# A change to a kernel

A Trainium2 kernel in raw Bass. Each change is traced through the code before it is run; then its result is given, and at the end why.

## The inputs

The reference program's inputs, by name, type and shape:

~~~text
L0_attn_x: float32 [32, 256, 128]
L0_attn_Wqkv: float32 [384, 128]
L0_attn_bqkv: float32 [384]
L0_attn_Wproj: float32 [128, 128]
L0_attn_bproj: float32 [128]
L0_ffn_w_router: float32 [128, 8]
L0_ffn_wi: float32 [8, 128, 512]
L0_ffn_wo: float32 [8, 512, 128]
~~~

## The kernel

This version passes the check below. Parts that the changes do not touch are left out, as marked.

~~~python
from contextlib import ExitStack
import numpy as np
import concourse.bass as bass
from concourse import mybir
F32 = mybir.dt.float32
F16 = mybir.dt.float16
I32 = mybir.dt.int32
ALU = mybir.AluOpType
ACT = mybir.ActivationFunctionType
AX = mybir.AxisListType.X
P = 128
B, T, D, H = 32, 256, 128, 16
DH = D // H
NTOK = B * T
TILES = NTOK // P
PAIRS = B // 2
PT = 2 * T
TP = PT // P
G = 4
HG = H // G
TERMS = 3
KR_ROWS = TERMS * HG * DH
M_ROWS = KR_ROWS + HG
CH = 32
NCH = T // CH
NE, CAP, FF = 8, 64, 512
NGRP = 8
SLOTS = NE * NGRP * CAP
ROW = D + 4
XROW = ROW + 2
COPIES = 4
EPS = 1e-5
SCALE = float(DH) ** -0.5
MSCALE = 256.0
BIG = 32768.0
DUMP = NGRP * CAP
NOWHERE = 1.0e6
def constants():
# ... lines 39 to 41 left out
    rt = np.tile(rope.T, (H, 1))
# ... lines 43 to 48 left out
    f["order"] = np.tile(8.0 - np.arange(NE), (P, TILES))
    f["grp"] = np.tile(np.arange(TILES) // (TILES // NGRP) * CAP, (P, 1))
    f["tok"] = rows[:, None] + P * np.arange(TILES)[None, :]
    f["dump"] = NTOK + rows[:, None] + P * np.arange(DUMP // P)[None, :]
    f["slot_e"] = np.tile(np.arange(SLOTS // P) // (SLOTS // P // NE), (P, 1))
# ... lines 54 to 62 left out
    before = (rows[:, None] < rows[None, :]).astype(np.float16)
    q, r = np.arange(CH), np.arange(CH)
    kmask = np.where(q[None, :] > r[:, None], -BIG, 0.0)
    return {
# ... lines 67 to 70 left out
        "kmask": np.tile(kmask, (1, G * PT // CH)).astype(np.float16),
        "qhot": np.tile(np.eye(CH) * BIG, (1, G * NCH * HG)).astype(np.float16),
        "kones": np.stack([np.where(np.arange(HG)[:, None] == hh, MSCALE, 0.0) * np.ones((1, G * PT)) for hh in range(HG)]).astype(np.float16),
    }, at
def sweep(eng, body, start, loop_from, loop_to, end):
    for n in range(start, loop_from):
        body(n, n % 2, n // 2)
    with eng.Fori(0, (loop_to - loop_from) // 2) as it:
        for k in range(2):
            n0 = loop_from + k
            body(it * 2 + n0, n0 % 2, it + n0 // 2)
    for n in range(loop_to, end):
        body(n, n % 2, n // 2)
def within(n, lo, hi):
    return lo <= n < hi if isinstance(n, int) else True
def need(eng, sem, value):
    if not isinstance(value, int) or value > 0:
        eng.wait_ge(sem, value)
def hold(eng, sem, value, seen):
    if not isinstance(value, int):
        eng.wait_ge(sem, value)
        eng.sem_inc(seen, 1)
    elif value > 0:
        eng.wait_ge(sem, value)
def pair_of(view, n):
    return view[n] if isinstance(n, int) else view[bass.ds(n, 1)].rearrange("a p t d -> p (a t) d")
def attend_and_mix(nc, a, at):
    ctx = ExitStack()
    with ctx:
        def sb(name, shape, dt=F32):
            return ctx.enter_context(nc.sbuf_tensor(name, shape, dt))
        def sem(name):
            return ctx.enter_context(nc.semaphore(name))
        def sem2(name):
            return [sem(f"{name}{i}") for i in range(2)]
        qk_dram = nc.dram_tensor("qk_parts", (PAIRS, 4, P, PT), F16, kind="Internal").ap()
        m_dram = nc.dram_tensor("maxima", (2, 2, P, CH), F16, kind="Internal").ap()
        slot_dram = nc.dram_tensor("slot_rows", (SLOTS, ROW), F32, kind="Internal").ap()
        acc_dram = nc.dram_tensor("sum_rows", (NTOK + DUMP, D), F32, kind="Internal").ap()
        cf = sb("cf_sb", [P, a["cf"].shape[1]])
        def const(name):
            return cf[:, at[name][0]:at[name][1]]
        before = sb("before_sb", [P, P], F16)
        ones16 = sb("ones16", [P, P], F16)
# ... lines 115 to 123 left out
        b_all = sb("b_all", [P, D])
        xd = sb("xd", [P, TILES, XROW])
# ... lines 126 to 138 left out
        x_res = [shared[:, 6 * PT + PT * i:6 * PT + PT * (i + 1)].rearrange("p (t d) -> p t d", t=TP) for i in range(2)]
# ... lines 140 to 153 left out
        stage = [sb(f"stage{i}", [P, TP, XROW]) for i in range(2)]
        lg = sb("lg", [P, TILES, NE])
        PS = ctx.enter_context(nc.psum_tensor("PS", [P, 8 * 512], F32))
        def bank(k, n=1):
            return PS[:, 512 * k:512 * (k + n)]
# ... lines 159 to 163 left out
        xt_ps = sem("xt_ps"); xt_done = sem("xt_done")
# ... lines 165 to 168 left out
        r_dve = sem("route_dve"); r_exp = sem("route_exp"); r_hot = sem("route_hot"); r_ps = sem("route_ps")
        r_kept = sem("route_kept"); r_beside = sem("route_beside"); r_pool = sem("route_pool")
        routed = sem("routed")
# ... lines 172 to 174 left out
        xres_in = sem2("xres_in"); xres_done = sem("xres_done")
# ... lines 176 to 187 left out
        SPE = SLOTS // NE // P
# ... lines 189 to 198 left out
        def wide(t):
            return t.rearrange("p (t e) -> p t e", e=NE)
        def each(t):
            return t[:, :, None].to_broadcast([P, TILES, NE])
        e_lg, tmp = [x_in[k][:].rearrange("p t d -> p (t d)") for k in range(2)]
        hot32 = [xn[k][:].rearrange("p t d -> p (t d)") for k in range(2)]
        hot16 = [lg[:].bitcast(F16).rearrange("p t e -> p (t e)")[:, PT * k:PT * k + PT] for k in range(2)]
        queued = [xt[k][:] for k in range(2)]
        tile_room = [parts[k][:].bitcast(F32).rearrange("p j t -> p (j t)") for k in range(2)]
        ahead_in_tile = [tile_room[k][:, 0:PT] for k in range(2)]
        tile_total = [tile_room[k][:, PT:2 * PT] for k in range(2)]
        total, top0, top1, rank0, rank1, place, pos, over = [zero_tile[:, TILES * k:TILES * k + TILES] for k in range(8)]
        top, rank = [top0, top1], [rank0, rank1]
        block = ctx.enter_context(nc.Block())
        def task_view(t):
            b_, c = divmod(t, NCH)
            i = NCH - 1 - c // 2 if c % 2 == 0 else NCH // 2 - 1 - c // 2
            if i >= NCH // 2:
                return b_, i, bank(3, 2).rearrange("p (g t) -> p g t", g=G)
            return b_, i, bank(5).rearrange("p (g t) -> p g t", g=G)
        @block.sync
        def _(sp):
# ... lines 221 to 237 left out
            def norm(n, u, h):
                if within(n, 1, PAIRS - 1):
                    need(sp, xn_done, n * TP)
                    sp.dma_start(x_in[1 - u][:], pair_of(x_v, n + 1)).then_inc(x_loaded[1 - u], 16)
                if within(n, 0, PAIRS):
                    fill = slot_fill[:, None, :].to_broadcast([P, SLOTS // P // PAIRS, ROW])
                    sp.dma_start(pair_of(slot_v, n), fill).then_inc(s_slot0, 16)
                if within(n, 1, PAIRS + 1):
                    v = 1 - u
                    sp.wait_ge(xn_done, n * TP)
                    sp.dma_start(xd[:, bass.ds(n * TP - TP, TP), 0:D], xn[v][:]).then_inc(xd_copied[v], 16)
                if within(n, 3, PAIRS + 3):
                    v = 1 - u
                    sp.wait_ge(low_done, 2 * (n - 2))
                    sp.dma_start(qk_dram[bass.ds(n - 3, 1)].rearrange("a x p t -> p (a x) t"),
                                 parts[v][:]).then_inc(parts_stored[v], 16)
# ... lines 254 to 264 left out
            def part_rows(pair, part):
                return qk_dram[pair, part].rearrange("(g r) t -> r g t", g=G) if isinstance(pair, int) else \
                    qk_dram[bass.ds(pair, 1), part].rearrange("a (g r) t -> r (a g) t", g=G)
            Q_HI, Q_LO, K_HI, K_LO = range(4)
            def load_max_operands(n, v):
                for term, part in enumerate((Q_HI, Q_HI, Q_LO)):
                    sp.dma_start(qb[v][32 * term:32 * term + 32], part_rows(n, part)).then_inc(qb_loaded[v], 16)
                for term, part in enumerate((K_HI, K_LO, K_HI)):
                    sp.dma_start(kr[v][32 * term:32 * term + 32], part_rows(n, part)).then_inc(kr_loaded[v], 16)
            def load_main_operands(n, v):
                for term, part in enumerate((Q_HI, Q_HI, Q_LO)):
                    sp.dma_start(qm[v][32 * term:32 * term + 32], part_rows(n, part)).then_inc(qm_loaded[v], 16)
                for term, part in enumerate((K_HI, K_LO, K_HI)):
                    for hh in range(HG):
                        r0 = 32 * term + DH * hh
                        src = part_rows(n, part)[DH * hh:DH * hh + DH]
                        sp.dma_start(kp[v][hh][r0:r0 + DH], src).then_inc(kp_loaded[v], 16)
            sp.wait_ge(parts_stored[0], 16)
            sp.wait_ge(s_init, 16 * 12)
            load_max_operands(0, 0)
            for n in range(15, PAIRS + 3):
                norm(n, n % 2, n // 2)
            sp.wait_ge(parts_stored[0], 16 * PAIRS // 2)
            sp.wait_ge(parts_stored[1], 16 * PAIRS // 2)
            def attend(n, u, h):
                w = 1 - u
                if within(n, -1, PAIRS - 1):
                    need(sp, s1_ps, 8 * n)
                    load_main_operands(n + 1, w)
                if within(n, -1, PAIRS - 2):
                    hold(sp, qbd_done, 8 * (n + 1), seen_sp)
                    hold(sp, mx_ps, 16 * (n + 1), seen_sp)
                    load_max_operands(n + 2, u)
                if within(n, 0, PAIRS):
                    if isinstance(n, int) and n == 0:
                        sp.wait_ge(routed, 1)
                    need(sp, scattered[u], 128 * h)
                    sp.dma_start(stage[u][:], xd[:, bass.ds(n * TP, TP), :]).then_inc(stage_in[u], 16)
                    need(sp, sum_stored[u], 16 * h)
                    sp.dma_start(x_res[u], pair_of(x_v, n)).then_inc(xres_in[u], 16)
                if within(n, -1, PAIRS - 1):
                    for b_ in range(2):
                        sp.wait_ge(mt_done, 2 * (n + 1) + b_ + 1)
                        sp.dma_start(m_dram[w, b_], mxt[:, b_, :]).then_inc(m_out[b_], 16)
                        sp.wait_ge(m_out[b_], 16 * (n + 2))
                        sp.dma_start(qm[w][KR_ROWS:M_ROWS, :, b_ * T:(b_ + 1) * T],
                                     m_dram[w, b_].rearrange("(r g i) q -> r g (i q)", r=HG, g=G)).then_inc(m_in[b_], 16)
                if within(n, 1, PAIRS + 1):
                    sp.wait_ge(res_done, 2 * n)
                    sp.dma_start(pair_of(acc_v, n - 1), x_res[w]).then_inc(sum_stored[w], 16)
            sweep(sp, attend, -1, 1, 13, 17)
            def expert(e):
                u = e % 2
                if e == 0:
                    sp.wait_ge(scattered[0], 128 * PAIRS // 2)
                    sp.wait_ge(scattered[1], 128 * PAIRS // 2)
                    sp.wait_ge(res_done, 2 * PAIRS)
                if e >= 2:
                    sp.wait_ge(eo_ps, e - 1)
                    sp.wait_ge(eo_done, e - 1)
                sp.dma_start(sl[u][:, :, 0:ROW], slot_dram[e * SPE * P:(e + 1) * SPE * P, :]
                             .rearrange("(t p) d -> p t d", p=P)).then_inc(sl_in[u], 16)
                sp.dma_start(wi[u], a["wi"][e]).then_inc(we_in[u], 16)
                sp.dma_start(wo[u].rearrange("p (c d) -> p c d", c=FF // P), a["wo"][e].rearrange("(c p) d -> p c d", p=P)).then_inc(we_in[u], 16)
# ... lines 329 to 337 left out
        def _(pe):
# ... lines 339 to 344 left out
            def norm(n, u, h):
                w = 1 - u
                if within(n, 1, PAIRS + 1):
                    pe.wait_ge(xt_done, n)
                    need(pe, v_kept, 2 * (n - 1))
                    need(pe, lg_kept, 2 * (n - 1))
                    for t in range(TP):
                        c = t % 2 * (D + NE)
                        ins = nc.tensor.matmul(bank(4 + t // 2)[:, c:c + D + NE], xt[w][:, P * t:P * t + P], w_vr[:],
                                               start=True, stop=True)
                        if t % 2:
                            ins.then_inc(v_ps, 1)
                    for j in range(2):
                        need(pe, rot_done, 4 * (n - 2) + j + 1)
                        nc.tensor.matmul(bank(j), w_qk[:, j, :], xt[w][:], start=True, stop=True).then_inc(proj_ps, 1)
                if within(n, 0, PAIRS):
                    pe.wait_ge(xn_done, TP * (n + 1))
                    need(pe, xt_done, n - 1)
                    for t in range(TP):
                        ins = nc.tensor.transpose(bank(6 + u)[:, P * t:P * t + P], xn[u][:, t, :], ident)
                    ins.then_inc(xt_ps, 1)
                if within(n, 1, PAIRS + 1):
                    for j in range(2, 4):
                        need(pe, rot_done, 4 * (n - 2) + j + 1)
                        nc.tensor.matmul(bank(j), w_qk[:, j, :], xt[w][:], start=True, stop=True).then_inc(proj_ps, 1)
            sweep(pe, norm, 0, 2, 16, 17)
            pe.wait_ge(rot_done, 4 * PAIRS)
            pe.wait_ge(r_hot, 2)
            for k in range(2):
                nc.tensor.matmul(bank(k), before[:], hot16[k], start=True, stop=True)
                nc.tensor.matmul(bank(2 + k), ones16[:], hot16[k], start=True, stop=True).then_inc(r_ps, 1)
            pe.wait_ge(s_init, 16 * 12)
            pe.wait_ge(r_kept, 4)
            def max_task(n, v, t, loads):
                b_, i, view = task_view(t)
                if t % NCH == 0:
                    pe.wait_ge(qbd_done, 8 * n + 4 * (b_ + 1))
                if t == 0:
                    pe.wait_ge(kr_loaded[v], 48 * loads)
                need(pe, mx_done, 16 * n + t - 1)
                for g in range(G):
                    if i:
                        nc.tensor.matmul(view[:, g, 0:CH * i], qbd[b_][0:KR_ROWS, g, i].rearrange("p h q -> p (h q)"),
                                         kr[v][0:KR_ROWS, g, b_ * T:b_ * T + CH * i], start=True, stop=True)
                    ins = nc.tensor.matmul(view[:, g, CH * i:CH * i + CH], qbd[b_][:, g, i].rearrange("p h q -> p (h q)"),
                                           kr[v][:, g, b_ * T + CH * i:b_ * T + CH * i + CH], start=True, stop=True)
                ins.then_inc(mx_ps, 1)
            def attend(n, u, h):
                w = 1 - u
                loads = h + 1 if u == 0 else h + 2
                main, ahead, behind = within(n, 0, PAIRS), within(n, -1, PAIRS - 1), within(n, 1, PAIRS + 1)
                for k in range(2 * G):
                    b_, g = divmod(k, G)
                    if main:
                        if k == 0:
                            pe.wait_ge(qm_loaded[u], 48 * (h + 1))
                            pe.wait_ge(kp_loaded[u], 192 * (h + 1))
# ... lines 402 to 447 left out
                    if (k == 0 and behind) or (k > 0 and main):
# ... lines 449 to 451 left out
                        pe.wait_ge(p0_exp, m + 1)
                        pe.wait_ge(p1_exp, m + 1)
                        if pg == 0:
                            pe.wait_ge(vp_done[pb], 4 * (n + 1))
# ... lines 456 to 461 left out
                                ins = nc.tensor.matmul(dst, vp[pb][:, j, G * pg + hh, :], src, start=(pg == 0 and j == 0),
                                                       stop=(pg >= 2 and j == 1), skip_group_check=True)
                        ins.then_inc(pv_unit, 1)
            sweep(pe, attend, -1, 1, 13, 17)
            for e in range(NE):
                u = e % 2
                pe.wait_ge(sl_in[u], 16 * (e // 2 + 1))
                if e == 0:
                    pe.wait_ge(res_done, 2 * PAIRS)
                need(pe, st_done, e)
                for t in range(SPE):
# ... lines 473 to 488 left out
        def _(act):
            def norm(n, u, h):
                if within(n, 0, PAIRS):
                    act.wait_ge(mv_done, TP * (n + 1))
                    need(act, rstd_done, n)
                    if isinstance(n, int) and n == 0:
                        act.wait_ge(s_cf, 16)
                    nc.scalar.activation(dev[:], mv[:, :, 1], ACT.Sqrt, bias=const("eps")).then_inc(dev_done, 1)
                if within(n, 1, PAIRS + 1):
                    for s in range(2):
                        act.wait_ge(v_ps, 2 * (n - 1) + s + 1)
                        src = bank(4 + s)[:, 0:2 * (D + NE)].rearrange("p (t c) -> p t c", t=2)[:, :, 0:D]
                        nc.scalar.copy(v_all[:, bass.ds(n * TP - TP + 2 * s, 2), :], src).then_inc(v_kept, 1)
                if within(n, 0, PAIRS):
                    act.wait_ge(shift_done, n + 1)
                    if within(n, 2, 99):
                        need(act, xt_ps, n - 1)
                        act.wait_ge(xd_copied[u], 16 * h)
                    for t in range(TP):
                        nc.scalar.activation(xn[u][:, t, :], x_in[u][:, t, :], ACT.Identity, bias=shift[:, t:t + 1],
                                             scale=rstd[:, t:t + 1]).then_inc(xn_done, 1)
                    act.wait_ge(xt_ps, n + 1)
                    need(act, v_ps, 2 * (n - 1))
                    need(act, proj_ps, 4 * (n - 1))
                    nc.scalar.copy(xt[u][:], bank(6 + u)).then_inc(xt_done, 1)
                if within(n, 2, PAIRS + 2):
                    for s in range(2):
                        act.wait_ge(sum_done, 2 * (n - 2) + s + 1)
                        need(act, parts_stored[u], 16 * (h - 1) if True else 0) if within(n, 4, 99) else None
                        nc.scalar.copy(parts[u][:, 2 * s, :], rot[u][:, 2 * s, :]).then_inc(high_done, 1)
            for n in range(2):
                norm(n, n % 2, n // 2)
# ... lines 521 to 524 left out
                norm(it * 2 + 5, 1, it + 2)
            for n in range(16, 18):
                norm(n, n % 2, n // 2)
            act.wait_ge(r_dve, 2)
            nc.scalar.activation(e_lg, e_lg, ACT.Exp).then_inc(r_exp, 1)
            for k in range(2):
                act.wait_ge(parts_stored[k], 16 * PAIRS // 2)
            act.wait_ge(r_ps, 2)
            for k in range(2):
                nc.scalar.copy(tile_total[k], bank(2 + k)).then_inc(r_kept, 1)
                nc.scalar.copy(ahead_in_tile[k], bank(k)).then_inc(r_kept, 1)
            act.wait_ge(low_done, 2 * PAIRS)
            def spread_v(n, b_, j):
                src = v_all[:, bass.ds(n * TP + 2 * b_ + j, 1), :].rearrange("p a (g h d) -> p (a g) h d", g=G, h=HG)
                for g in range(G):
                    off = 9 * g if g < 3 else 0
                    ins = nc.scalar.copy(vp[b_][:, j, G * g:G * g + HG, off:off + DH], src[:, g])
                    if g % 2:
                        ins.then_inc(vp_done[b_], 1)
            def attend(n, u, h):
                main, behind = within(n, 0, PAIRS), within(n, 1, PAIRS + 1)
                if isinstance(n, int) and n == -1:
                    act.wait_ge(s_vones, 1)
                    spread_v(0, 0, 0)
                    spread_v(0, 0, 1)
                for k in range(2 * G):
                    q = k % 2
                    if main:
                        m = 8 * n + k
                        act.wait_ge(s0_ps, m + 1)
                        need(act, pv_unit, m - 1)
                        nc.scalar.activation(p0[q].rearrange("p h t -> p (h t)"), bank(0, 2), ACT.Exp, scale=SCALE).then_inc(p0_exp, 1)
                        act.wait_ge(s1_ps, m + 1)
                        nc.scalar.activation(p1[q].rearrange("p h t -> p (h t)"), bank(2), ACT.Exp, scale=SCALE).then_inc(p1_exp, 1)
                    if (k == 0 and behind) or (k == 4 and main):
                        done = 2 * n - 1 if k < 4 else 2 * n
                        act.wait_ge(pv_unit, 8 * n if k == 0 else 8 * n + 4)
                        need(act, ytr_ps, done)
                        nc.scalar.copy(y_u[:].rearrange("p s t -> p (s t)"), bank(6)).then_inc(yu_done, 1)
                    if k in (1, 2) and main:
                        if k == 1:
                            need(act, pv_unit, 8 * n)
                        spread_v(n, 1, k - 1)
                    if k in (5, 6) and within(n, 0, PAIRS - 1):
                        if k == 5:
                            act.wait_ge(pv_unit, 8 * n + 4)
                        spread_v(n + 1, 0, k - 5)
                    if (k == 2 and behind) or (k == 6 and main):
                        done = 2 * n - 1 if k < 4 else 2 * n
                        act.wait_ge(yt_ps, done + 1)
                        need(act, out_ps, done)
                        nc.scalar.copy(y_t[:], bank(7)[:, 0:T]).then_inc(yt_done, 1)
            sweep(act, attend, -1, 1, 13, 17)
            for e in range(NE):
                u = e % 2
                act.wait_ge(st_ps, e + 1)
                need(act, h_ps, 4 * (e - 1))
                nc.scalar.copy(s_t[u][:], bank(7)).then_inc(st_done, 1)
                for c in range(FF // P):
                    act.wait_ge(h_ps, 4 * e + c + 1)
# ... lines 585 to 587 left out
        def _(dve):
# ... lines 589 to 597 left out
            def rotate(n, u, j):
                dve.wait_ge(proj_ps, 4 * (n - 2) + j + 1)
                if within(n, 4, 99):
                    need(dve, low_done, 2 * (n - 3))
                nc.vector.scalar_tensor_tensor(
                    out=rot[u][:, j, :].rearrange("p (b t) -> p b t", b=2), in0=bank(j).rearrange("p (b t) -> p b t", b=2),
                    scalar=b_qk[:, j:j + 1], in1=tables[j][:, None, :].to_broadcast([P, 2, T]),
                    op0=ALU.add, op1=ALU.mult).then_inc(rot_done, 1)
            def norm(n, u, h):
                if within(n, 2, PAIRS + 2):
                    for s in range(2):
                        dve.wait_ge(v_ps, 2 * (n - 2) + s + 1)
                        dve.wait_ge(v_kept, 2 * (n - 2) + s + 1)
                        src = bank(4 + s)[:, 0:2 * (D + NE)].rearrange("p (t c) -> p t c", t=2)[:, :, D:D + NE]
                        nc.vector.tensor_copy(lg[:, bass.ds(n * TP - 2 * TP + 2 * s, 2), :], src).then_inc(lg_kept, 1)
                if within(n, 0, PAIRS):
                    dve.wait_ge(x_loaded[u], 16 * (h + 1))
                    for t in range(TP):
                        nc.vector.bn_stats(stats[:, t, :], x_in[u][:, t, :]).then_inc(stats_done, 1)
                    for t in range(TP):
                        hold(dve, stats_done, TP * n + t + 1, seen_dve)
                        nc.vector.bn_aggr(mv[:, t, :], stats[:, t, :]).then_inc(mv_done, 1)
                if within(n, 2, PAIRS + 2):
                    rotate(n, u, 0)
                if within(n, 0, PAIRS):
                    dve.wait_ge(dev_done, n + 1)
                    need(dve, xn_done, TP * n)
                    nc.vector.reciprocal(rstd[:], dev[:]).then_inc(rstd_done, 1)
                    dve.wait_ge(rstd_done, n + 1)
                    nc.vector.scalar_tensor_tensor(out=shift[:], in0=mv[:, :, 0], scalar=-1.0, in1=rstd[:],
                                                   op0=ALU.mult, op1=ALU.mult).then_inc(shift_done, 1)
                if within(n, 2, PAIRS + 2):
                    rotate(n, u, 1)
                    rotate(n, u, 2)
                    rotate(n, u, 3)
# ... lines 633 to 636 left out
                norm(it * 2 + 5, 1, it + 2)
            for n in range(16, 18):
                norm(n, n % 2, n // 2)
            steps = [0]
            def after(ins):
                steps[0] += 1
                ins.then_inc(r_dve, 1)
                dve.wait_ge(r_dve, steps[0])
            dve.wait_ge(lg_kept, 2 * PAIRS)
            dve.wait_ge(xn_done, TP * PAIRS)
            dve.wait_ge(xt_ps, PAIRS)
            dve.wait_ge(s_dump0, 16)
            for i in range(2):
                dve.wait_ge(xd_copied[i], 16 * PAIRS // 2)
            after(nc.vector.reduce_max(total, lg[:], AX))
            after(nc.vector.tensor_tensor(wide(e_lg), lg[:], each(total), ALU.subtract))
            dve.wait_ge(r_exp, 1)
            after(nc.vector.reduce_sum(total, wide(e_lg), AX))
            after(nc.vector.reciprocal(total, total))
            after(nc.vector.tensor_tensor(wide(e_lg), wide(e_lg), each(total), ALU.mult))
            for k in range(2):
                after(nc.vector.reduce_max(top[k], wide(e_lg), AX))
                after(nc.vector.tensor_tensor(wide(tmp), wide(e_lg), each(top[k]), ALU.is_equal))
                after(nc.vector.tensor_tensor(tmp, tmp, const("order"), ALU.mult))
                after(nc.vector.reduce_max(rank[k], wide(tmp), AX))
                after(nc.vector.tensor_tensor(wide(hot32[k]), wide(tmp), each(rank[k]), ALU.is_equal))
                nc.vector.tensor_copy(hot16[k], hot32[k]).then_inc(r_hot, 1)
                if k == 0:
                    after(nc.vector.scalar_tensor_tensor(out=e_lg, in0=hot32[0], scalar=-2.0, in1=e_lg, op0=ALU.mult, op1=ALU.add))
            nc.vector.tensor_scalar(xd[:, :, D + 1], rank[0], -1.0, float(NE), ALU.mult, ALU.add).then_inc(r_beside, 1)
            nc.vector.tensor_copy(xd[:, :, D], const("tok")).then_inc(r_beside, 1)
            nc.vector.tensor_copy(xd[:, :, D + 2], top[0]).then_inc(r_beside, 1)
            nc.vector.tensor_copy(xd[:, :, D + 3], top[1]).then_inc(r_beside, 1)
            dve.wait_ge(s_init, 16 * 12)
            masks = const("head_rows")
            def spread_q(n, v, b_, hh, h):
                if hh == 0 and b_ == 0:
                    dve.wait_ge(qb_loaded[v], 48 * (h + 1))
                if hh == 0:
                    need(dve, mx_ps, 16 * (n - 1) + 8 * (b_ + 1))
                nc.vector.tensor_scalar(qbd[b_][0:KR_ROWS, :, :, hh, :],
                                        qb[v][0:KR_ROWS, :, b_ * T:b_ * T + T].rearrange("p g (i q) -> p g i q", q=CH),
                                        masks[0:KR_ROWS, hh:hh + 1], None, ALU.mult).then_inc(qbd_done, 1)
            for hh in range(HG):
                spread_q(0, 0, 0, hh, 0)
            def attend(n, u, h):
                w = 1 - u
                main, ahead, behind = within(n, 0, PAIRS), within(n, -1, PAIRS - 1), within(n, 1, PAIRS + 1)
                for k in range(2 * G):
                    if ahead and k < 4:
                        spread_q(n + 1, w, 1, k, None)
                    if k >= 4 and within(n, -1, PAIRS - 2):
                        spread_q(n + 2, u, 0, k - 4, h + 1)
                    if ahead:
                        for t in (2 * k, 2 * k + 1):
                            b_, i, view = task_view(t)
                            dve.wait_ge(mx_ps, 16 * (n + 1) + t + 1)
                            if t % NCH == 0:
                                need(dve, m16_done, 2 * n + b_ + 1)
                            nc.vector.reduce_max(mx[:, b_, :, i], view[:, :, 0:CH * (i + 1)], AX).then_inc(mx_done, 1)
                        if k % 4 == 3:
                            dve.wait_ge(mx_done, 16 * (n + 1) + 8 * (b_ + 1))
                            need(dve, mt_done, 2 * n + b_ + 1)
                            nc.vector.tensor_scalar(mx16[:, b_, :], mx[:, b_].rearrange("p g i -> p (g i)"), -1.0 / MSCALE, None,
                                                    ALU.mult).then_inc(m16_done, 1)
                            dve.wait_ge(m16_done, 2 * (n + 1) + b_ + 1)
                            need(dve, m_out[b_], 16 * (n + 1))
                            nc.vector.transpose(mxt[:, b_, :], mx16[:, b_, :]).then_inc(mt_done, 1)
                    if (k == 1 and behind) or (k == 5 and main):
                        done = 2 * n - 1 if k < 4 else 2 * n
                        dve.wait_ge(ytr_ps, done + 1)
                        need(dve, yt_ps, done)
                        v4 = bank(7).rearrange("p (j s c) -> p j s c", j=2, s=2)
                        for j in range(2):
                            va = v4[:, j, 0, :].rearrange("p (h c) -> p h c", h=HG)[:, :, 0:27].rearrange("p h (g e) -> p h g e", e=9)
                            vb = v4[:, j, 1, :].rearrange("p (h c) -> p h c", h=HG)
                            nc.vector.reciprocal(y_r[:, j, 0, :, :], va[:, :, :, DH]).then_inc(yr_done, 1)
                            nc.vector.reciprocal(y_r[:, j, 1, :, 0], vb[:, :, DH]).then_inc(yr_done, 1)
                        for j in range(2):
                            va = v4[:, j, 0, :].rearrange("p (h c) -> p h c", h=HG)[:, :, 0:27].rearrange("p h (g e) -> p h g e", e=9)
                            vb = v4[:, j, 1, :].rearrange("p (h c) -> p h c", h=HG)
                            yv = y_n[:, j, :].rearrange("p (g h d) -> p h g d", g=G, h=HG)
                            dve.wait_ge(yr_done, 4 * done + 2 * j + 2)
                            nc.vector.tensor_tensor(yv[:, :, 0:3, :], va[:, :, :, 0:DH], y_r[:, j, 0, :, :, None].to_broadcast([P, HG, 3, DH]),
                                                    ALU.mult).then_inc(yn_done, 1)
                            nc.vector.tensor_tensor(yv[:, :, 3, :], vb[:, :, 0:DH], y_r[:, j, 1, :, 0:1].to_broadcast([P, HG, DH]),
                                                    ALU.mult).then_inc(yn_done, 1)
                    if (k == 3 and behind) or (k == 7 and main):
                        done = 2 * n - 1 if k < 4 else 2 * n
                        b_ = 1 if k < 4 else 0
                        dve.wait_ge(out_ps, done + 1)
                        dve.wait_ge(xres_done, n if k < 4 else n + 1)
                        v = w if k < 4 else u
                        rows = x_res[v][:, 2 * b_:2 * b_ + 2, :]
                        nc.vector.tensor_tensor(rows, bank(7)[:, 0:T].rearrange("p (j d) -> p j d", j=2),
                                                rows, ALU.add).then_inc(res_done, 1)
            sweep(dve, attend, -1, 1, 13, 17)
            for e in range(NE):
                u = e % 2
                dve.wait_ge(sl_in[u], 16 * (e // 2 + 1))
                need(dve, moe_out[u], 64 * (e // 2))
                first = meta[u][:, :, 0]
                gate = meta[u][:, :, 1]
                nc.vector.tensor_scalar(first, sl[u][:, :, D + 1], float(e), None, ALU.is_equal).then_inc(d_meta, 1)
                nc.vector.tensor_tensor(meta[u][:, :, 2], sl[u][:, :, D + 2], sl[u][:, :, D + 3], ALU.subtract).then_inc(d_meta, 1)
                nc.vector.tensor_tensor(meta_i[u][:], sl[u][:, :, D], const("dump"), ALU.min).then_inc(idx_done, 1)
                dve.wait_ge(d_meta, 4 * e + 2)
                nc.vector.tensor_tensor(gate, first, meta[u][:, :, 2], ALU.mult).then_inc(d_meta, 1)
                dve.wait_ge(d_meta, 4 * e + 3)
                nc.vector.tensor_tensor(gate, gate, sl[u][:, :, D + 3], ALU.add).then_inc(d_meta, 1)
# ... lines 747 to 751 left out
        def _(pool):
# ... lines 753 to 762 left out
            for i in range(2):
                for hh in range(HG):
                    nc.gpsimd.memset(kp[i][hh][:].bitcast(F32), 0.0).then_inc(kp_zero, 1)
            def norm(n, u, h):
                for s in range(2):
                    pool.wait_ge(rot_done, 4 * (n - 2) + 2 * s + 2)
                    nc.gpsimd.tensor_tensor(rot[u][:, 2 * s, :], rot[u][:, 2 * s, :], rot[u][:, 2 * s + 1, :], ALU.add).then_inc(sum_done, 1)
                for s in range(2):
                    pool.wait_ge(high_done, 2 * (n - 2) + s + 1)
                    nc.gpsimd.tensor_tensor(parts[u][:, 2 * s + 1, :], rot[u][:, 2 * s, :], parts[u][:, 2 * s, :], ALU.subtract).then_inc(low_done, 1)
            sweep(pool, norm, 2, 2, 16, 18)
            steps = [0]
            def after(ins):
                steps[0] += 1
                ins.then_inc(r_pool, 1)
                pool.wait_ge(r_pool, steps[0])
            pool.wait_ge(r_kept, 4)
            pool.wait_ge(proj_ps, 4 * PAIRS)
            pool.wait_ge(r_beside, 4)
            npt = TILES // NGRP
            tv = [t.rearrange("p (g i e) -> p g i e", g=NGRP, i=npt) for t in tile_total]
# ... lines 784 to 791 left out
            for k in range(2):
# ... lines 793 to 803 left out
                if k == 0:
                    after(ins)
            ins.then_inc(routed, 1)
            pool.wait_ge(ball_done, 1)
            pool.wait_ge(s_slot0, 16 * PAIRS)
            def attend(n, u, h):
                main = within(n, 0, PAIRS)
                if main:
                    pool.wait_ge(xres_in[u], 16 * (h + 1))
                    nc.gpsimd.tensor_tensor(x_res[u], x_res[u], b_all[:, None, :].to_broadcast([P, TP, D]), ALU.add).then_inc(xres_done, 1)
                    hold(pool, stage_in[u], 16 * (h + 1), seen_pool)
                for k in range(2 * G):
                    if main:
                        t, c = divmod(k, 2)
                        nc.gpsimd.indirect_dma_start(
                            slot_dram, bass.IndirectOffsetOnAxis(ap=stage[u][:].bitcast(I32)[:, t, ROW + c:ROW + c + 1], axis=0),
                            stage[u][:, t, 0:ROW], None, bounds_check=SLOTS - 1, oob_is_err=False).then_inc(scattered[u], 16)
            sweep(pool, attend, 0, 2, 16, 16)
            pool.wait_ge(s_dump0, 16)
            for u in range(2):
                pool.wait_ge(sum_stored[u], 16 * PAIRS // 2)
            for e in range(NE):
                u = e % 2
                pool.wait_ge(idx_done, e + 1)
                pool.wait_ge(eo_done, e + 1)
                if e:
                    pool.wait_ge(moe_out[1 - u], 64 * ((e + 1) // 2))
                for t in range(SPE):
                    nc.gpsimd.indirect_dma_start(
# ... lines 833 to 835 left out
def kernel(**inputs):
# ... lines 837 to 858 left out
    args = {n: nc.dram_tensor(n, v.shape, mybir.dt.from_np(v.dtype), kind="ExternalInput").ap() for n, v in arrays.items()}
    args["out"] = nc.dram_tensor("out", (NTOK, D), F32, kind="ExternalOutput").ap()
# ... lines 861 to 864 left out
~~~

## The check

Each version is built for the chip and then run in the instruction-level simulator with its race detector on. The run must end, and the outputs must be finite and agree with the reference within bounds. A version can fail by a data race, a semaphore race, a deadlock, NaN or inf, wrong values, a read of memory that it has not written, or a refusal by the build. The simulator fills memory that was never written with NaN and refuses most reads of bytes that still belong to an earlier tile.

## Change 1, to the kernel above

~~~diff
--- before.py
+++ after.py
@@ -92,6 +92,11 @@
         eng.sem_inc(seen, 1)
     elif value > 0:
         eng.wait_ge(sem, value)
+def sent_beside(n, u, h):
+    if not isinstance(n, int):
+        return [(n - 3, 1 - u, h - 1 if u else h - 2)]
+    pairs = [n - 3] if 3 <= n < 13 else [2 * n - 16, 2 * n - 15] if 13 <= n < 16 else []
+    return [(p, p % 2, p // 2) for p in pairs]
 def pair_of(view, n):
     return view[n] if isinstance(n, int) else view[bass.ds(n, 1)].rearrange("a p t d -> p (a t) d")
 def attend_and_mix(nc, a, at):
@@ -279,29 +284,35 @@
                         r0 = 32 * term + DH * hh
                         src = part_rows(n, part)[DH * hh:DH * hh + DH]
                         sp.dma_start(kp[v][hh][r0:r0 + DH], src).then_inc(kp_loaded[v], 16)
+            sp.wait_ge(s_init, 16 * 12)
+            norm(15, 1, 7)
             sp.wait_ge(parts_stored[0], 16)
-            sp.wait_ge(s_init, 16 * 12)
             load_max_operands(0, 0)
-            for n in range(15, PAIRS + 3):
-                norm(n, n % 2, n // 2)
+            norm(16, 0, 8)
+            sp.wait_ge(parts_stored[1], 16)
+            load_max_operands(1, 1)
+            norm(17, 1, 8)
+            load_main_operands(0, 0)
+            norm(18, 0, 9)
             sp.wait_ge(parts_stored[0], 16 * PAIRS // 2)
             sp.wait_ge(parts_stored[1], 16 * PAIRS // 2)
             def attend(n, u, h):
                 w = 1 - u
-                if within(n, -1, PAIRS - 1):
-                    need(sp, s1_ps, 8 * n)
-                    load_main_operands(n + 1, w)
-                if within(n, -1, PAIRS - 2):
+                if within(n, 0, PAIRS - 2):
                     hold(sp, qbd_done, 8 * (n + 1), seen_sp)
                     hold(sp, mx_ps, 16 * (n + 1), seen_sp)
                     load_max_operands(n + 2, u)
                 if within(n, 0, PAIRS):
-                    if isinstance(n, int) and n == 0:
-                        sp.wait_ge(routed, 1)
-                    need(sp, scattered[u], 128 * h)
-                    sp.dma_start(stage[u][:], xd[:, bass.ds(n * TP, TP), :]).then_inc(stage_in[u], 16)
                     need(sp, sum_stored[u], 16 * h)
                     sp.dma_start(x_res[u], pair_of(x_v, n)).then_inc(xres_in[u], 16)
+                for pair, v, hp in sent_beside(n, u, h):
+                    if isinstance(n, int) and pair == 0:
+                        sp.wait_ge(routed, 1)
+                    need(sp, scattered[v], 128 * hp)
+                    sp.dma_start(stage[v][:], xd[:, bass.ds(pair * TP, TP), :]).then_inc(stage_in[v], 16)
+                if within(n, 0, PAIRS - 1):
+                    need(sp, s1_ps, 8 * n)
+                    load_main_operands(n + 1, w)
                 if within(n, -1, PAIRS - 1):
                     for b_ in range(2):
                         sp.wait_ge(mt_done, 2 * (n + 1) + b_ + 1)
@@ -312,7 +323,7 @@
                 if within(n, 1, PAIRS + 1):
                     sp.wait_ge(res_done, 2 * n)
                     sp.dma_start(pair_of(acc_v, n - 1), x_res[w]).then_inc(sum_stored[w], 16)
-            sweep(sp, attend, -1, 1, 13, 17)
+            sweep(sp, attend, -1, 5, 13, 17)
             def expert(e):
                 u = e % 2
                 if e == 0:
@@ -368,13 +379,20 @@
                         need(pe, rot_done, 4 * (n - 2) + j + 1)
                         nc.tensor.matmul(bank(j), w_qk[:, j, :], xt[w][:], start=True, stop=True).then_inc(proj_ps, 1)
             sweep(pe, norm, 0, 2, 16, 17)
+            pe.wait_ge(s_init, 16 * 12)
             pe.wait_ge(rot_done, 4 * PAIRS)
-            pe.wait_ge(r_hot, 2)
-            for k in range(2):
-                nc.tensor.matmul(bank(k), before[:], hot16[k], start=True, stop=True)
-                nc.tensor.matmul(bank(2 + k), ones16[:], hot16[k], start=True, stop=True).then_inc(r_ps, 1)
-            pe.wait_ge(s_init, 16 * 12)
-            pe.wait_ge(r_kept, 4)
+            pe.wait_ge(v_kept, 2 * PAIRS)
+            pe.wait_ge(lg_kept, 2 * PAIRS)
+            pe.wait_ge(xt_done, PAIRS)
+            def queues():
+                pe.wait_ge(r_hot, 2)
+                pe.wait_ge(p0_exp, 16)
+                pe.wait_ge(p1_exp, 16)
+                pe.wait_ge(res_done, 3)
+                for i in range(2):
+                    nc.tensor.matmul(bank(i), before[:], hot16[i], start=True, stop=True)
+                    nc.tensor.matmul(bank((2, 7)[i]), ones16[:], hot16[i], start=True, stop=True).then_inc(r_ps, 1)
+                pe.wait_ge(r_kept, 4)
             def max_task(n, v, t, loads):
                 b_, i, view = task_view(t)
                 if t % NCH == 0:
@@ -395,6 +413,8 @@
                 main, ahead, behind = within(n, 0, PAIRS), within(n, -1, PAIRS - 1), within(n, 1, PAIRS + 1)
                 for k in range(2 * G):
                     b_, g = divmod(k, G)
+                    if isinstance(n, int) and (n, k) == (2, 0):
+                        queues()
                     if main:
                         if k == 0:
                             pe.wait_ge(qm_loaded[u], 48 * (h + 1))
@@ -462,7 +482,7 @@
                                 ins = nc.tensor.matmul(dst, vp[pb][:, j, G * pg + hh, :], src, start=(pg == 0 and j == 0),
                                                        stop=(pg >= 2 and j == 1), skip_group_check=True)
                         ins.then_inc(pv_unit, 1)
-            sweep(pe, attend, -1, 1, 13, 17)
+            sweep(pe, attend, -1, 3, 13, 17)
             for e in range(NE):
                 u = e % 2
                 pe.wait_ge(sl_in[u], 16 * (e // 2 + 1))
@@ -525,14 +545,6 @@
                 norm(it * 2 + 5, 1, it + 2)
             for n in range(16, 18):
                 norm(n, n % 2, n // 2)
-            act.wait_ge(r_dve, 2)
-            nc.scalar.activation(e_lg, e_lg, ACT.Exp).then_inc(r_exp, 1)
-            for k in range(2):
-                act.wait_ge(parts_stored[k], 16 * PAIRS // 2)
-            act.wait_ge(r_ps, 2)
-            for k in range(2):
-                nc.scalar.copy(tile_total[k], bank(2 + k)).then_inc(r_kept, 1)
-                nc.scalar.copy(ahead_in_tile[k], bank(k)).then_inc(r_kept, 1)
             act.wait_ge(low_done, 2 * PAIRS)
             def spread_v(n, b_, j):
                 src = v_all[:, bass.ds(n * TP + 2 * b_ + j, 1), :].rearrange("p a (g h d) -> p (a g) h d", g=G, h=HG)
@@ -549,6 +561,16 @@
                     spread_v(0, 0, 1)
                 for k in range(2 * G):
                     q = k % 2
+                    if isinstance(n, int) and (n, k) == (0, 1):
+                        act.wait_ge(r_dve, 2)
+                        nc.scalar.activation(e_lg, e_lg, ACT.Exp).then_inc(r_exp, 1)
+                    if isinstance(n, int) and (n, k) == (2, 0):
+                        for i in range(2):
+                            act.wait_ge(parts_stored[i], 16 * PAIRS // 2)
+                        act.wait_ge(r_ps, 2)
+                        for i in range(2):
+                            nc.scalar.copy(ahead_in_tile[i], bank(i)).then_inc(r_kept, 1)
+                            nc.scalar.copy(tile_total[i], bank((2, 7)[i])).then_inc(r_kept, 1)
                     if main:
                         m = 8 * n + k
                         act.wait_ge(s0_ps, m + 1)
@@ -574,7 +596,7 @@
                         act.wait_ge(yt_ps, done + 1)
                         need(act, out_ps, done)
                         nc.scalar.copy(y_t[:], bank(7)[:, 0:T]).then_inc(yt_done, 1)
-            sweep(act, attend, -1, 1, 13, 17)
+            sweep(act, attend, -1, 3, 13, 17)
             for e in range(NE):
                 u = e % 2
                 act.wait_ge(st_ps, e + 1)
@@ -637,36 +659,6 @@
                 norm(it * 2 + 5, 1, it + 2)
             for n in range(16, 18):
                 norm(n, n % 2, n // 2)
-            steps = [0]
-            def after(ins):
-                steps[0] += 1
-                ins.then_inc(r_dve, 1)
-                dve.wait_ge(r_dve, steps[0])
-            dve.wait_ge(lg_kept, 2 * PAIRS)
-            dve.wait_ge(xn_done, TP * PAIRS)
-            dve.wait_ge(xt_ps, PAIRS)
-            dve.wait_ge(s_dump0, 16)
-            for i in range(2):
-                dve.wait_ge(xd_copied[i], 16 * PAIRS // 2)
-            after(nc.vector.reduce_max(total, lg[:], AX))
-            after(nc.vector.tensor_tensor(wide(e_lg), lg[:], each(total), ALU.subtract))
-            dve.wait_ge(r_exp, 1)
-            after(nc.vector.reduce_sum(total, wide(e_lg), AX))
-            after(nc.vector.reciprocal(total, total))
-            after(nc.vector.tensor_tensor(wide(e_lg), wide(e_lg), each(total), ALU.mult))
-            for k in range(2):
-                after(nc.vector.reduce_max(top[k], wide(e_lg), AX))
-                after(nc.vector.tensor_tensor(wide(tmp), wide(e_lg), each(top[k]), ALU.is_equal))
-                after(nc.vector.tensor_tensor(tmp, tmp, const("order"), ALU.mult))
-                after(nc.vector.reduce_max(rank[k], wide(tmp), AX))
-                after(nc.vector.tensor_tensor(wide(hot32[k]), wide(tmp), each(rank[k]), ALU.is_equal))
-                nc.vector.tensor_copy(hot16[k], hot32[k]).then_inc(r_hot, 1)
-                if k == 0:
-                    after(nc.vector.scalar_tensor_tensor(out=e_lg, in0=hot32[0], scalar=-2.0, in1=e_lg, op0=ALU.mult, op1=ALU.add))
-            nc.vector.tensor_scalar(xd[:, :, D + 1], rank[0], -1.0, float(NE), ALU.mult, ALU.add).then_inc(r_beside, 1)
-            nc.vector.tensor_copy(xd[:, :, D], const("tok")).then_inc(r_beside, 1)
-            nc.vector.tensor_copy(xd[:, :, D + 2], top[0]).then_inc(r_beside, 1)
-            nc.vector.tensor_copy(xd[:, :, D + 3], top[1]).then_inc(r_beside, 1)
             dve.wait_ge(s_init, 16 * 12)
             masks = const("head_rows")
             def spread_q(n, v, b_, hh, h):
@@ -679,10 +671,84 @@
                                         masks[0:KR_ROWS, hh:hh + 1], None, ALU.mult).then_inc(qbd_done, 1)
             for hh in range(HG):
                 spread_q(0, 0, 0, hh, 0)
+            steps = [0]
+            def last_step():
+                if steps[0]:
+                    dve.wait_ge(r_dve, steps[0])
+            def counted(ins):
+                steps[0] += 1
+                ins.then_inc(r_dve, 1)
+            def mark(k):
+                last_step()
+                counted(nc.vector.tensor_tensor(wide(tmp), wide(e_lg), each(top[k]), ALU.is_equal))
+            def order(k):
+                last_step()
+                counted(nc.vector.tensor_tensor(tmp, tmp, const("order"), ALU.mult))
+            def first_marked(k):
+                last_step()
+                counted(nc.vector.reduce_max(rank[k], wide(tmp), AX))
+            def one_hot(k):
+                last_step()
+                counted(nc.vector.tensor_tensor(wide(hot32[k]), wide(tmp), each(rank[k]), ALU.is_equal))
+            def best(k):
+                last_step()
+                counted(nc.vector.reduce_max(top[k], wide(e_lg), AX))
+            def route(n, k):
+                if (n, k) == (0, 0):
+                    dve.wait_ge(xn_done, TP * PAIRS)
+                    dve.wait_ge(xt_ps, PAIRS)
+                    dve.wait_ge(s_dump0, 16)
+                    for i in range(2):
+                        dve.wait_ge(xd_copied[i], 16 * PAIRS // 2)
+                    dve.wait_ge(lg_kept, 2 * PAIRS)
+                    counted(nc.vector.reduce_max(total, lg[:], AX))
+                    last_step()
+                    counted(nc.vector.tensor_tensor(wide(e_lg), lg[:], each(total), ALU.subtract))
+                if (n, k) == (0, 2):
+                    dve.wait_ge(r_exp, 1)
+                    counted(nc.vector.reduce_sum(total, wide(e_lg), AX))
+                    last_step()
+                    counted(nc.vector.reciprocal(total, total))
+                if (n, k) == (0, 3):
+                    last_step()
+                    counted(nc.vector.tensor_tensor(wide(e_lg), wide(e_lg), each(total), ALU.mult))
+                if (n, k) == (0, 4):
+                    best(0)
+                if (n, k) == (0, 5):
+                    mark(0)
+                if (n, k) == (0, 6):
+                    order(0)
+                if (n, k) == (0, 7):
+                    first_marked(0)
+                if (n, k) == (1, 0):
+                    one_hot(0)
+                if (n, k) == (1, 1):
+                    last_step()
+                    nc.vector.tensor_copy(hot16[0], hot32[0]).then_inc(r_hot, 1)
+                    counted(nc.vector.scalar_tensor_tensor(out=e_lg, in0=hot32[0], scalar=-2.0, in1=e_lg, op0=ALU.mult, op1=ALU.add))
+                if (n, k) == (1, 2):
+                    best(1)
+                if (n, k) == (1, 3):
+                    mark(1)
+                if (n, k) == (1, 4):
+                    order(1)
+                if (n, k) == (1, 5):
+                    first_marked(1)
+                if (n, k) == (1, 6):
+                    one_hot(1)
+                if (n, k) == (1, 7):
+                    last_step()
+                    nc.vector.tensor_copy(hot16[1], hot32[1]).then_inc(r_hot, 1)
+                    nc.vector.tensor_scalar(xd[:, :, D + 1], rank[0], -1.0, float(NE), ALU.mult, ALU.add).then_inc(r_beside, 1)
+                    nc.vector.tensor_copy(xd[:, :, D], const("tok")).then_inc(r_beside, 1)
+                    nc.vector.tensor_copy(xd[:, :, D + 2], top[0]).then_inc(r_beside, 1)
+                    nc.vector.tensor_copy(xd[:, :, D + 3], top[1]).then_inc(r_beside, 1)
             def attend(n, u, h):
                 w = 1 - u
                 main, ahead, behind = within(n, 0, PAIRS), within(n, -1, PAIRS - 1), within(n, 1, PAIRS + 1)
                 for k in range(2 * G):
+                    if isinstance(n, int):
+                        route(n, k)
                     if ahead and k < 4:
                         spread_q(n + 1, w, 1, k, None)
                     if k >= 4 and within(n, -1, PAIRS - 2):
@@ -730,7 +796,7 @@
                         rows = x_res[v][:, 2 * b_:2 * b_ + 2, :]
                         nc.vector.tensor_tensor(rows, bank(7)[:, 0:T].rearrange("p (j d) -> p j d", j=2),
                                                 rows, ALU.add).then_inc(res_done, 1)
-            sweep(dve, attend, -1, 1, 13, 17)
+            sweep(dve, attend, -1, 3, 13, 17)
             for e in range(NE):
                 u = e % 2
                 dve.wait_ge(sl_in[u], 16 * (e // 2 + 1))
@@ -771,6 +837,12 @@
                     pool.wait_ge(high_done, 2 * (n - 2) + s + 1)
                     nc.gpsimd.tensor_tensor(parts[u][:, 2 * s + 1, :], rot[u][:, 2 * s, :], parts[u][:, 2 * s, :], ALU.subtract).then_inc(low_done, 1)
             sweep(pool, norm, 2, 2, 16, 18)
+            def add_bias(n, u, h):
+                pool.wait_ge(xres_in[u], 16 * (h + 1))
+                nc.gpsimd.tensor_tensor(x_res[u], x_res[u], b_all[:, None, :].to_broadcast([P, TP, D]), ALU.add).then_inc(xres_done, 1)
+            pool.wait_ge(ball_done, 1)
+            for n in range(3):
+                add_bias(n, n % 2, n // 2)
             steps = [0]
             def after(ins):
                 steps[0] += 1
@@ -804,21 +876,17 @@
                 if k == 0:
                     after(ins)
             ins.then_inc(routed, 1)
-            pool.wait_ge(ball_done, 1)
             pool.wait_ge(s_slot0, 16 * PAIRS)
             def attend(n, u, h):
-                main = within(n, 0, PAIRS)
-                if main:
-                    pool.wait_ge(xres_in[u], 16 * (h + 1))
-                    nc.gpsimd.tensor_tensor(x_res[u], x_res[u], b_all[:, None, :].to_broadcast([P, TP, D]), ALU.add).then_inc(xres_done, 1)
-                    hold(pool, stage_in[u], 16 * (h + 1), seen_pool)
-                for k in range(2 * G):
-                    if main:
-                        t, c = divmod(k, 2)
-                        nc.gpsimd.indirect_dma_start(
-                            slot_dram, bass.IndirectOffsetOnAxis(ap=stage[u][:].bitcast(I32)[:, t, ROW + c:ROW + c + 1], axis=0),
-                            stage[u][:, t, 0:ROW], None, bounds_check=SLOTS - 1, oob_is_err=False).then_inc(scattered[u], 16)
-            sweep(pool, attend, 0, 2, 16, 16)
+                add_bias(n, u, h)
+                for pair, v, hp in sent_beside(n, u, h):
+                    hold(pool, stage_in[v], 16 * (hp + 1), seen_pool)
+                    for t in range(TP):
+                        for c in range(2):
+                            nc.gpsimd.indirect_dma_start(
+                                slot_dram, bass.IndirectOffsetOnAxis(ap=stage[v][:].bitcast(I32)[:, t, ROW + c:ROW + c + 1], axis=0),
+                                stage[v][:, t, 0:ROW], None, bounds_check=SLOTS - 1, oob_is_err=False).then_inc(scattered[v], 16)
+            sweep(pool, attend, 3, 3, 13, 16)
             pool.wait_ge(s_dump0, 16)
             for u in range(2):
                 pool.wait_ge(sum_stored[u], 16 * PAIRS // 2)
~~~

### Trace

1. Hunks in order.
 - `sent_beside`: maps step n to (pair, slot, half).
 - SP prologue: `s_init` wait moved up; `load_max_operands(1, 1)` and `load_main_operands(0, 0)` set between norm(16), norm(17) and norm(18).
 - SP `attend`: order is now max load, `x_res`, stage, main load; stage comes three steps later; loop 5..13.
 - PE: the rank matmuls become `queues()` at (2,0), in banks 0, 1, 2, 7; new waits; loop 3..13.
 - ACT: exp of `e_lg` at (0,1), copies to `tile_room` at (2,0).
 - DVE: routing split over steps (0,0)..(1,7).
 - Pool: `add_bias` for 0..2 before routing, scatters follow `sent_beside`, loop 3..13.

2. Index arithmetic. Symbolic n=5 has u=1, h=2, giving pair 2, slot 0, hp=1. n=6 has u=0, h=3, giving pair 3, slot 1, hp=1. n=12 (h=6) gives pair 9, slot 1, hp=4. Pool's loop starts at 3: u=1, h=1 gives (0,0,0); n=4 gives (1,1,0). Statically, 13, 14 and 15 give 10/11, 12/13, 14/15; 16 and n<3 give none. All 16 pairs go once, 8 scatters of 16 each, so `scattered[u]` ends at 1024 = `128 * PAIRS // 2`. Loop lengths are 8 and 10, both even.

3. Early loads. Is pair 1 in `qk_dram` when `load_max_operands(1, 1)` reads it? `sp.wait_ge(parts_stored[1], 16)` precedes it, and ACT refills `parts` only behind `need(act, parts_stored[u], 16 * (h - 1)...)`, so the first 16 belong to pair 1. `load_main_operands(0, 0)` reads pair 0, already waited for. `kp` zeros come from Pool before its norm; SP's waits on `low_done` follow those in Pool order, though any explicit `kp_zero` wait is in left-out lines. Declarations of `qm`, `qb`, `kr` and most aliases are also left out, so aliasing there cannot be settled.

4. SP order in steady state. Step n=0: `qbd_done` 8 and `mx_ps` 16 come from attend(-1), then `load_max_operands(2,0)` overwrites slot 0, already consumed. `need(sp, s1_ps, 8 * n)` still stands before both the main load and the `m_in` writes to `qm[w]`; at n=1 it is 8, pair 0's scores complete.
 `x_res` at n=0 no longer sits behind `routed`. Its `shared` bytes may have been norm data; the two full `parts_stored` waits (128 each) imply every `low_done`, hence the end of the norm arithmetic on `rot`. At n=2 slot 0 waits `sum_stored[0]` 16, from SP step 1.

5. PE's removed `r_kept` wait. Formerly it also covered evacuation before `max_task` writes banks 3..5. Who covers it now? `rot_done` 64 covers banks 0..3, `v_kept` 32 and `lg_kept` 32 cover both readers of banks 4 and 5, `xt_done` 16 covers 6 and 7. `s_init` stays ahead of all.

6. `queues()` at (2,0). Banks 0/1 and 2 held scores; `p0_exp` 16 and `p1_exp` 16 are the last exps of n=1 (m=15). Bank 7 carries transposes, projection and output; `res_done` counts 1 at (0,7), 2 at (1,3), 3 at (1,7), the last being DVE's read of `bank(7)[:, 0:T]`. So bank 7 is read out. The PSUM page of the Trainium skill makes simultaneous access by two engines to one bank and quadrant an error; `pe.wait_ge(r_kept, 4)` closes the other side, since PE writes no score or transpose before ACT's four copies. Outputs are 512 fp32, one bank. Bank 6's open sum is untouched, as `start=True` clears bits only in its own bank.

7. Can `queues()` hang? `r_hot` 2 comes at DVE (1,7), before that step's reductions, which need `mx_ps` 48, issued by PE in step 1. `res_done` 3 needs `xres_done` 2, from Pool's early `add_bias(1)`, fed by SP step 1. It needs `out_ps` 3 too; that matmul is in the left-out PE lines. DVE and ACT place the steps that feed it and read it at k=4,5,6,7 of the same n, which fits PE step 1, but the line is unseen. ACT at (2,0) first waits for `r_ps` 2, owing nothing to PE.

8. ACT (0,1) against DVE. DVE (0,0) raises `r_dve` to 2 without needing ACT beyond norm. ACT reaches (0,1) after `s0_ps` 1 and `s1_ps` 1. DVE (0,2) waits for `r_exp`; PE (0,0) needs the pair 0 maxima, all done at DVE(-1), and early `mx_done` values. No cycle.

9. DVE dependencies, where the VectorE page warns that a same-engine read-after-write needs a wait. Counts: max 1, wait, subtract 2, ACT exp, sum 3, wait, reciprocal 4; wait 4, multiply 5; `best(0)` 6, `mark` 7, `order` 8, `first_marked` 9, `one_hot` 10, each behind `last_step`. At (1,1) the wait is 10; the cast and the `e_lg` update both only read `hot32[0]`; update is 11. `best(1)` waits 11 and so on to 16; (1,7) waits 16 before `hot16[1]` and the `xd` columns. Overwriting `tmp` at (1,3) follows its last reader, count 10. `hot16` overlays `lg`, last read at count 2.

10. First use of the overlays. (0,0) retains `xn_done`, `xt_ps`, `xd_copied`, `s_dump0`, `lg_kept`. These free `x_in`, `xn`, `zero_tile` and complete `lg`. ACT's writes into `parts` keep both full `parts_stored` waits. Pool's `queued` in `xt` keeps `proj_ps` 64.

11. Pool. `add_bias(2)` needs `xres_in[0]` 32; SP gets there through `res_done` 2 at DVE (1,3), which needs only `xres_done` 1. Routing then needs `r_kept` and `r_beside`, neither dependent on Pool. `xres_done` 4 is first wanted at DVE (3,7), from Pool step 3, after routing. SP step 3 loads `x_res` pair 3 before it waits for `routed`, so Pool and SP do not face each other. `ball_done`'s producer is left out; its wait merely moved before the first `b_all` read.

12. Stage reuse in the tail. SP n=13 pair 10 waits `scattered[0]` 640, covering pairs 0..8, sent by Pool step 11; pair 11 waits 640 on slot 1, ending with pair 9 at step 12. n=14 waits 768, after Pool step 13. Pool step 13 needs `xres_in[1]`, loaded before the stage transfers. The stage counts 16 * (hp+1) are each consumed before the next load on that slot.

13. Weighing: no printed line gives a fault. The riskiest new access is the bank 7 rank matmul, closed by `pe.wait_ge(res_done, 3)` before and `pe.wait_ge(r_kept, 4)` after. The remaining doubt is unseen aliasing of the routing scratch with attention buffers, and the unseen place of the output matmul. A pass is forecast.

Verdict before the run: it passes the check (chance of passing: 77 in 100).

### Result

The version passed the check.

## Why change 1 passed

A near version failed with a data race:

~~~text
RaceCondition: Single-core race (core 0)
READ(xd) without proper synchronization with prior op WRITE(xd) which is Pool instruction #126, but this READ is only synchronized with Pool instructions through #98. The current op is SDMA packets on HWDGE queue of SP (qSPDynamicHW) engines 0,1,2,3,4,5,6,7,8,9,10,11,12,13,14,15 (#224 on engine 0).
Prior Instruction I-6763 :  PL TensorCopy wait:S[route_pool]>=26 out=[dt.int32@xd_set+132:[[8576, 128], [134, 64]]] in=[dt.float32@zero_tile_set+384:[[512, 128], [1, 64]]]  update:S[route_pool]++1
[cut]
~~~

From that version to this one (the hunks that bear on the fault; 2 others are left out):

~~~diff
--- before.py
+++ after.py
@@ -311,13 +321,8 @@
                         sp.dma_start(qm[w][KR_ROWS:M_ROWS, :, b_ * T:(b_ + 1) * T],
                                      m_dram[w, b_].rearrange("(r g i) q -> r g (i q)", r=HG, g=G)).then_inc(m_in[b_], 16)
-                for pair, v, hp in sent_beside(n, u, h):
-                    if isinstance(n, int) and pair == 0:
-                        sp.wait_ge(routed, 1)
-                    need(sp, scattered[v], 128 * hp)
-                    sp.dma_start(stage[v][:], xd[:, bass.ds(pair * TP, TP), :]).then_inc(stage_in[v], 16)
                 if within(n, 1, PAIRS + 1):
                     sp.wait_ge(res_done, 2 * n)
                     sp.dma_start(pair_of(acc_v, n - 1), x_res[w]).then_inc(sum_stored[w], 16)
-            sweep(sp, attend, -1, 3, 13, 17)
+            sweep(sp, attend, -1, 5, 13, 17)
             def expert(e):
                 u = e % 2
~~~

The most fragile edge is `routed`. The new `sent_beside` gives pair 0 to step 3, and SP emits `sp.wait_ge(routed, 1)` only under `isinstance(n, int) and pair == 0`. `sweep` passes Python integers only outside its hardware loop. With `sweep(sp, attend, -1, 5, 13, 17)` steps 3 and 4 are unrolled, so step 3 emits the wait before the first `stage` load from `xd`. Later loads follow that wait in SP's program. Start 5 also keeps the two-step body whole: 8 steps.

The near version used `sweep(sp, attend, -1, 3, 13, 17)`. There step 3 is the loop's first trip, `n` is symbolic, the test is false while building, and no `routed` wait exists at all. The message fits: an SP HWDGE READ of `xd`, ordered with Pool only through #98, meets Pool #126, I-6763, a TensorCopy to `xd_set+132`. Column 132 is `ROW`, the scatter index that routing writes before it raises `routed`. In the kernel before the change, `n == 0` was static and its guard fired.

The deciding rule comes from the code (a guard evaluated at build time); the message shows the missing order. The near version on a chip: not run.

The trace in hindsight. The forecast was right. Step 11 comes nearest the deciding edge: SP step 3 "waits for `routed`". It takes that wait as given; no step tests the `isinstance` guard against the loop start, though steps 1 and 2 had 5..13 and its 8 steps. Step 13 ranks bank 7 as riskiest instead.

Step 7 is false in "first waits for `r_ps` 2": at (2,0) ACT first waits for `parts_stored[0]` and `parts_stored[1]`, each at 128. Step 11 is false in "neither dependent on Pool": `r_kept` follows `queues()`, whose `res_done` 3 needs `xres_done` 2 from Pool's `add_bias(1)`, and `r_beside` follows DVE's waits for `xres_done` 1. Those `add_bias` calls precede routing in Pool's program, so no deadlock follows.

Steps 3, 7 and 11 leave aliasing, the output matmul and `ball_done`'s producer to left-out lines. The pass settles for the simulator that none of these breaks this version; on a chip, not run.

To carry over. When work moves to a later step of a partly unrolled sweep, check that every wait guarded by `isinstance(n, int)` still falls on an unrolled step, because inside the hardware loop it is silently not emitted.
